# Paired-field transposes with a ring of gather slots, DMA-placed field operands, and part of the weight residual work moved to GpSimd

A Trainium2 kernel in raw Bass, reviewed for correctness before it was run.

## The reference

~~~python
import numpy as np
import jax
import jax.numpy as jnp
def _softmax(x, axis=-1):
    return jax.nn.softmax(x, axis=axis)
def _gelu(x):
    return jax.nn.gelu(x, approximate=True)
def _silu(x):
    return jax.nn.silu(x)
def _sigmoid(x):
    return jax.nn.sigmoid(x)
def _layernorm(x, axis=-1, eps=1e-05):
    m = jnp.mean(x, axis=axis, keepdims=True)
    v = jnp.var(x, axis=axis, keepdims=True)
    return (x - m) / jnp.sqrt(v + eps)
def _scatter_add(tgt, idx, src, axis=0):
    return tgt.at[idx].add(src)
def _segment_sum(src, seg, n):
    return jax.ops.segment_sum(src, seg, n)
kernel_name = 'mk_dlrm_tower_d1_rec_r8_53db66'
def setup_inputs(seed: int=0):
    np.random.seed(seed)
    _w = jnp.asarray
    def _rec_inputs():
        import jax
        import jax.numpy as jnp
        _tk = jax.random.key(seed)
        dense_ctx = jax.random.normal(jax.random.fold_in(_tk, 190), (512, 16), jnp.float32)
        ids = jnp.stack([jax.random.randint(jax.random.fold_in(_tk, 200 + f), (512,), 0, v, jnp.int32) for f, v in enumerate([1000, 125000, 1000, 125000, 125000, 1250, 1000, 1250, 1000, 1000, 1250, 1000, 12500, 1250, 12500, 1250, 1250, 12500, 1250, 12500, 1000, 1250, 12500, 12500, 1000, 1000, 1000, 1250, 1250, 1250, 1000, 12500])], axis=1)
        tbl_0 = 0.05 * jax.random.normal(jax.random.fold_in(_tk, 500 + 0), (1000, 64), jnp.float32)
        tbl_1 = 0.05 * jax.random.normal(jax.random.fold_in(_tk, 500 + 1), (125000, 64), jnp.float32)
        tbl_2 = 0.05 * jax.random.normal(jax.random.fold_in(_tk, 500 + 2), (1000, 64), jnp.float32)
        tbl_3 = 0.05 * jax.random.normal(jax.random.fold_in(_tk, 500 + 3), (125000, 64), jnp.float32)
        tbl_4 = 0.05 * jax.random.normal(jax.random.fold_in(_tk, 500 + 4), (125000, 64), jnp.float32)
        tbl_5 = 0.05 * jax.random.normal(jax.random.fold_in(_tk, 500 + 5), (1250, 64), jnp.float32)
        tbl_6 = 0.05 * jax.random.normal(jax.random.fold_in(_tk, 500 + 6), (1000, 64), jnp.float32)
        tbl_7 = 0.05 * jax.random.normal(jax.random.fold_in(_tk, 500 + 7), (1250, 64), jnp.float32)
        tbl_8 = 0.05 * jax.random.normal(jax.random.fold_in(_tk, 500 + 8), (1000, 64), jnp.float32)
        tbl_9 = 0.05 * jax.random.normal(jax.random.fold_in(_tk, 500 + 9), (1000, 64), jnp.float32)
        tbl_10 = 0.05 * jax.random.normal(jax.random.fold_in(_tk, 500 + 10), (1250, 64), jnp.float32)
        tbl_11 = 0.05 * jax.random.normal(jax.random.fold_in(_tk, 500 + 11), (1000, 64), jnp.float32)
        tbl_12 = 0.05 * jax.random.normal(jax.random.fold_in(_tk, 500 + 12), (12500, 64), jnp.float32)
        tbl_13 = 0.05 * jax.random.normal(jax.random.fold_in(_tk, 500 + 13), (1250, 64), jnp.float32)
        tbl_14 = 0.05 * jax.random.normal(jax.random.fold_in(_tk, 500 + 14), (12500, 64), jnp.float32)
        tbl_15 = 0.05 * jax.random.normal(jax.random.fold_in(_tk, 500 + 15), (1250, 64), jnp.float32)
        tbl_16 = 0.05 * jax.random.normal(jax.random.fold_in(_tk, 500 + 16), (1250, 64), jnp.float32)
        tbl_17 = 0.05 * jax.random.normal(jax.random.fold_in(_tk, 500 + 17), (12500, 64), jnp.float32)
        tbl_18 = 0.05 * jax.random.normal(jax.random.fold_in(_tk, 500 + 18), (1250, 64), jnp.float32)
        tbl_19 = 0.05 * jax.random.normal(jax.random.fold_in(_tk, 500 + 19), (12500, 64), jnp.float32)
        tbl_20 = 0.05 * jax.random.normal(jax.random.fold_in(_tk, 500 + 20), (1000, 64), jnp.float32)
        tbl_21 = 0.05 * jax.random.normal(jax.random.fold_in(_tk, 500 + 21), (1250, 64), jnp.float32)
        tbl_22 = 0.05 * jax.random.normal(jax.random.fold_in(_tk, 500 + 22), (12500, 64), jnp.float32)
        tbl_23 = 0.05 * jax.random.normal(jax.random.fold_in(_tk, 500 + 23), (12500, 64), jnp.float32)
        tbl_24 = 0.05 * jax.random.normal(jax.random.fold_in(_tk, 500 + 24), (1000, 64), jnp.float32)
        tbl_25 = 0.05 * jax.random.normal(jax.random.fold_in(_tk, 500 + 25), (1000, 64), jnp.float32)
        tbl_26 = 0.05 * jax.random.normal(jax.random.fold_in(_tk, 500 + 26), (1000, 64), jnp.float32)
        tbl_27 = 0.05 * jax.random.normal(jax.random.fold_in(_tk, 500 + 27), (1250, 64), jnp.float32)
        tbl_28 = 0.05 * jax.random.normal(jax.random.fold_in(_tk, 500 + 28), (1250, 64), jnp.float32)
        tbl_29 = 0.05 * jax.random.normal(jax.random.fold_in(_tk, 500 + 29), (1250, 64), jnp.float32)
        tbl_30 = 0.05 * jax.random.normal(jax.random.fold_in(_tk, 500 + 30), (1000, 64), jnp.float32)
        tbl_31 = 0.05 * jax.random.normal(jax.random.fold_in(_tk, 500 + 31), (12500, 64), jnp.float32)
        _rk = jax.random.fold_in(_tk, 7)
        W_top1 = 0.0441942 * jax.random.normal(jax.random.fold_in(_tk, 801), (512, 512), jnp.float32)
        W_top2 = 0.0441942 * jax.random.normal(jax.random.fold_in(_tk, 802), (512, 256), jnp.float32)
        W_top3 = 0.0625 * jax.random.normal(jax.random.fold_in(_tk, 803), (256, 1), jnp.float32)
        b_top1 = jnp.zeros((512,), jnp.float32)
        b_top2 = jnp.zeros((256,), jnp.float32)
        return (dense_ctx, ids, tbl_0, tbl_1, tbl_2, tbl_3, tbl_4, tbl_5, tbl_6, tbl_7, tbl_8, tbl_9, tbl_10, tbl_11, tbl_12, tbl_13, tbl_14, tbl_15, tbl_16, tbl_17, tbl_18, tbl_19, tbl_20, tbl_21, tbl_22, tbl_23, tbl_24, tbl_25, tbl_26, tbl_27, tbl_28, tbl_29, tbl_30, tbl_31, W_top1, b_top1, W_top2, b_top2, W_top3)
    dense_ctx, ids, tbl_0, tbl_1, tbl_2, tbl_3, tbl_4, tbl_5, tbl_6, tbl_7, tbl_8, tbl_9, tbl_10, tbl_11, tbl_12, tbl_13, tbl_14, tbl_15, tbl_16, tbl_17, tbl_18, tbl_19, tbl_20, tbl_21, tbl_22, tbl_23, tbl_24, tbl_25, tbl_26, tbl_27, tbl_28, tbl_29, tbl_30, tbl_31, W_top1, b_top1, W_top2, b_top2, W_top3 = _rec_inputs()
    def _L0_rec_setup():
        import jax, jax.numpy as jnp
        import numpy as np
        BATCH = 1024
        NUM_FIELDS = 32
        EMBED_DIM = 64
        NUM_IX = NUM_FIELDS * (NUM_FIELDS - 1) // 2
        key = jax.random.key(seed)
        kx, kk = jax.random.split(key)
        x = jax.random.normal(kx, (BATCH, NUM_FIELDS, EMBED_DIM), dtype=jnp.float32)
        fan = EMBED_DIM + EMBED_DIM
        limit = float(np.sqrt(6.0 / fan))
        kernel = jax.random.uniform(kk, (EMBED_DIM, NUM_IX, EMBED_DIM), dtype=jnp.float32, minval=-limit, maxval=limit)
        return {'x': x, 'kernel': kernel}
    _L0_rec_all = _L0_rec_setup()
    _L0_rec_in = {k: v for k, v in _L0_rec_all.items() if k in ('kernel',)}
    del _L0_rec_all
    return {'dense_ctx': dense_ctx, 'ids': ids, 'tbl_0': tbl_0, 'tbl_1': tbl_1, 'tbl_2': tbl_2, 'tbl_3': tbl_3, 'tbl_4': tbl_4, 'tbl_5': tbl_5, 'tbl_6': tbl_6, 'tbl_7': tbl_7, 'tbl_8': tbl_8, 'tbl_9': tbl_9, 'tbl_10': tbl_10, 'tbl_11': tbl_11, 'tbl_12': tbl_12, 'tbl_13': tbl_13, 'tbl_14': tbl_14, 'tbl_15': tbl_15, 'tbl_16': tbl_16, 'tbl_17': tbl_17, 'tbl_18': tbl_18, 'tbl_19': tbl_19, 'tbl_20': tbl_20, 'tbl_21': tbl_21, 'tbl_22': tbl_22, 'tbl_23': tbl_23, 'tbl_24': tbl_24, 'tbl_25': tbl_25, 'tbl_26': tbl_26, 'tbl_27': tbl_27, 'tbl_28': tbl_28, 'tbl_29': tbl_29, 'tbl_30': tbl_30, 'tbl_31': tbl_31, 'W_top1': W_top1, 'b_top1': b_top1, 'W_top2': W_top2, 'b_top2': b_top2, 'W_top3': W_top3, 'L0_rec_kernel': _L0_rec_in['kernel']}
def reference(dense_ctx, ids, tbl_0, tbl_1, tbl_2, tbl_3, tbl_4, tbl_5, tbl_6, tbl_7, tbl_8, tbl_9, tbl_10, tbl_11, tbl_12, tbl_13, tbl_14, tbl_15, tbl_16, tbl_17, tbl_18, tbl_19, tbl_20, tbl_21, tbl_22, tbl_23, tbl_24, tbl_25, tbl_26, tbl_27, tbl_28, tbl_29, tbl_30, tbl_31, W_top1, b_top1, W_top2, b_top2, W_top3, L0_rec_kernel):
    import jax
    import jax.numpy as jnp
    def _L0_rec_ref(x, kernel):
        import jax, jax.numpy as jnp
        import numpy as np
        BATCH = 1024
        NUM_FIELDS = 32
        EMBED_DIM = 64
        NUM_IX = NUM_FIELDS * (NUM_FIELDS - 1) // 2
        num_fields = x.shape[1]
        row, col = np.triu_indices(num_fields, k=1)
        p = x[:, row]
        q = x[:, col]
        out = jnp.einsum('bni,oni,bno->bn', p, kernel, q)
        return out
    e = jnp.stack([tbl_0[ids[:, 0]], tbl_1[ids[:, 1]], tbl_2[ids[:, 2]], tbl_3[ids[:, 3]], tbl_4[ids[:, 4]], tbl_5[ids[:, 5]], tbl_6[ids[:, 6]], tbl_7[ids[:, 7]], tbl_8[ids[:, 8]], tbl_9[ids[:, 9]], tbl_10[ids[:, 10]], tbl_11[ids[:, 11]], tbl_12[ids[:, 12]], tbl_13[ids[:, 13]], tbl_14[ids[:, 14]], tbl_15[ids[:, 15]], tbl_16[ids[:, 16]], tbl_17[ids[:, 17]], tbl_18[ids[:, 18]], tbl_19[ids[:, 19]], tbl_20[ids[:, 20]], tbl_21[ids[:, 21]], tbl_22[ids[:, 22]], tbl_23[ids[:, 23]], tbl_24[ids[:, 24]], tbl_25[ids[:, 25]], tbl_26[ids[:, 26]], tbl_27[ids[:, 27]], tbl_28[ids[:, 28]], tbl_29[ids[:, 29]], tbl_30[ids[:, 30]], tbl_31[ids[:, 31]]], axis=1)
    z = _L0_rec_ref(e, L0_rec_kernel)
    z = z.reshape(z.shape[0], -1)
    h = jnp.concatenate([z, dense_ctx], axis=1)
    h = jnp.maximum(h @ W_top1 + b_top1, 0.0)
    h = jnp.maximum(h @ W_top2 + b_top2, 0.0)
    y = h @ W_top3
    return y
_drawn_inputs = setup_inputs
def setup_inputs(seed=0):
    import zlib
    import numpy as np
    out = dict(_drawn_inputs(seed))
    spreads = {'b_top1': (0.0, 0.1), 'b_top2': (0.0, 0.1)}
    factors = {'tbl_0': 2.78, 'tbl_17': 2.683}
    for name, (base, spread) in spreads.items():
        noise = np.random.default_rng([zlib.crc32(name.encode()), seed]).standard_normal(out[name].shape)
        drawn = base * np.exp(spread * noise) if base else spread * noise
        out[name] = jnp.asarray(drawn.astype(out[name].dtype))
    for name, factor in factors.items():
        out[name] = (out[name] * factor).astype(out[name].dtype)
    return out
~~~

## The kernel before

This version passed the check below.

~~~python
import numpy as np
import concourse.bass as bass
from concourse import mybir
from contextlib import ExitStack
B, F, D = 512, 32, 64
P = 128
BT = B // P
NK = F // 2
DENSE, H1, H2 = 16, 512, 256
TILES = [(k, j) for k in range(NK) for j in range(k + 1)]
FIRST = [k * (k + 1) // 2 for k in range(NK + 1)]
NT = len(TILES)
TG = 4
NG = NT // TG
GW = TG * P
W_SLOTS = 4
RAW_SLOTS = 3
P_SLOTS = 4
X_SLOTS = 4
UNITS_PER_BANK = 64
LAST_BANK = 3
def z_units():
    out, u = [], 0
    for k, j in TILES:
        if j == k:
            out.append([(1, LAST_BANK, k % 4, 24 + k // 4)])
            continue
        units = []
        for side in range(2):
            w = u % UNITS_PER_BANK
            units.append((side, u // UNITS_PER_BANK, w % 4, 2 * (w // 4)))
            u += 1
        out.append(units)
    return out
Z_UNITS = z_units()
LAST_TILE = {(q, grp): m for m in range(NT) for _, q, grp, _ in Z_UNITS[m]}
BANK_FULL = [max(LAST_TILE[q, grp] for grp in range(4)) + 1 for q in range(LAST_BANK + 1)]
def lead(k):
    return 0 if k < 6 else 3
def plan():
    weights = [[] for _ in range(NT + 1)]
    fields = [[] for _ in range(NT + 1)]
    banks = [[] for _ in range(NT + 1)]
    for g in range(NG):
        weights[max(0, TG * (g - W_SLOTS + 1) + 1)].append(g)
    for k in range(NK):
        fields[FIRST[k] - lead(k)] += [2 * k, 2 * k + 1]
    for q in range(LAST_BANK):
        banks[BANK_FULL[q] + 3].append(q)
    return weights, fields, banks
WEIGHTS_AT, FIELDS_AT, BANKS_AT = plan()
def tower(nc, ids, tables, kp, w1, b1, w2, b2, w3, dense_t, ident, ones, dense_sel, out):
    f32, f32r, i32 = mybir.dt.float32, mybir.dt.float32r, mybir.dt.int32
    ALU, ACT = mybir.AluOpType, mybir.ActivationFunctionType
    with ExitStack() as ctx:
        def sb(name, shape, dt=f32):
            return ctx.enter_context(nc.sbuf_tensor(name, shape, dt))
        def pb(name, shape):
            return ctx.enter_context(nc.psum_tensor(name, shape, f32))
        def sem(name):
            return ctx.enter_context(nc.semaphore(name))
        idx = sb("idx", [P, BT, F], i32)
        rows = sb("rows", [P, F, BT, 2, D])
        ident_sb = sb("ident_sb", [P, P])
        ones_sb = sb("ones_sb", [P, 62])
        dense_sel_sb = sb("dense_sel_sb", [DENSE, 4, 32])
        dense_sb = sb("dense_sb", [DENSE, B])
        x = sb("x", [P, X_SLOTS, 2, B], f32r)
        e_pair = sb("e_pair", [P, NK, B])
        raw = sb("raw", [P, RAW_SLOTS, 2, GW])
        k_high = sb("k_high", [P, 2, GW], f32r)
        k_low = sb("k_low", [P, 2, GW], f32r)
        w_a = sb("w_a", [P, W_SLOTS, GW], f32r)
        w_b = sb("w_b", [P, W_SLOTS, GW], f32r)
        prod = sb("prod", [P, P_SLOTS, 2, B])
        z = sb("z", [P, 4, B])
        w1_sb = sb("w1_sb", [P, 4, H1])
        w2_sb = sb("w2_sb", [P, H1 // P, H2])
        w3_sb = sb("w3_sb", [P, H2 // P])
        b1_sb = sb("b1_sb", [P, H1 // P])
        b2_sb = sb("b2_sb", [P, H2 // P])
        h1 = sb("h1", [P, H1 // P, B])
        h2 = sb("h2", [P, H2 // P, B])
        y = sb("y", [1, B])
        u_ps = pb("u_ps", [P, 2, 2, B])
        t_ps = pb("t_ps", [P, 2, B])
        z_ps = pb("z_ps", [P, B])
        z_last_ps = pb("z_last_ps", [P, B])
        h1_ps = u_ps[:].rearrange("p a b n -> p (a b) n")
        ids_in = sem("ids_in")
        consts_in = sem("consts_in")
        mlp_in = sem("mlp_in")
        gathered = [sem(f"gathered_{c}") for c in range(F)]
        raw_in = [sem(f"raw_in_{s}") for s in range(RAW_SLOTS)]
        low_placed = [sem(f"low_placed_{s}") for s in range(W_SLOTS)]
        k_high_done = sem("k_high_done")
        k_low_done = sem("k_low_done")
        high_placed = sem("high_placed")
        doubled = sem("doubled")
        transposed = sem("transposed")
        e_done = sem("e_done")
        x_done = sem("x_done")
        u_done = sem("u_done")
        prod_done = sem("prod_done")
        summed = sem("summed")
        bank_out = sem("bank_out")
        h1_acc = sem("h1_acc")
        h1_done = sem("h1_done")
        h2_acc = sem("h2_acc")
        h2_done = sem("h2_done")
        y_acc = sem("y_acc")
        y_done = sem("y_done")
        stored = sem("stored")
        block = ctx.enter_context(nc.Block())
        @block.sync
        def _(sp):
            sp.dma_start(idx[:], ids.rearrange("(t p) f -> p t f", p=P)).then_inc(ids_in, 16)
            def load_raw(n):
                if n >= RAW_SLOTS:
                    sp.wait_ge(k_low_done, 2 * (n - RAW_SLOTS) + 2)
                    sp.wait_ge(high_placed, 2 * (n - RAW_SLOTS) + 2)
                sp.dma_start(raw[:, n % RAW_SLOTS, :, :].rearrange("p a n -> p (a n)"),
                             kp[:, 2 * GW * n:2 * GW * (n + 1)]).then_inc(raw_in[n % RAW_SLOTS], 16)
            load_raw(0)
            sp.dma_start(ident_sb[:], ident).then_inc(consts_in, 16)
            sp.dma_start(ones_sb[:], ones).then_inc(consts_in, 16)
            sp.dma_start(dense_sel_sb[:], dense_sel).then_inc(consts_in, 16)
            sp.dma_start(dense_sb[:], dense_t).then_inc(consts_in, 16)
            for n in range(1, RAW_SLOTS):
                load_raw(n)
            for g in range(NG):
                slot = g % W_SLOTS
                if g >= W_SLOTS:
                    sp.wait_ge(u_done, TG * (g - W_SLOTS + 1))
                sp.wait_ge(k_low_done, g + 1)
                sp.dma_start(w_a[D:P, slot, :].bitcast(f32), k_low[0:D, g % 2, :].bitcast(f32)).then_inc(low_placed[slot], 16)
                sp.dma_start(w_b[0:D, slot, :].bitcast(f32), k_low[D:P, g % 2, :].bitcast(f32)).then_inc(low_placed[slot], 16)
                if g % 2 == 1 and g // 2 + RAW_SLOTS < NG // 2:
                    load_raw(g // 2 + RAW_SLOTS)
                if g == W_SLOTS:
                    sp.dma_start(w1_sb[:], w1.rearrange("(q p) n -> p q n", p=P)).then_inc(mlp_in, 16)
                    sp.dma_start(w2_sb[:], w2.rearrange("(q p) n -> p q n", p=P)).then_inc(mlp_in, 16)
                    sp.dma_start(w3_sb[:], w3).then_inc(mlp_in, 16)
                    sp.dma_start(b1_sb[:], b1).then_inc(mlp_in, 16)
                    sp.dma_start(b2_sb[:], b2).then_inc(mlp_in, 16)
            sp.wait_ge(y_done, 1)
            sp.dma_start(out, y[:]).then_inc(stored, 16)
            sp.wait_ge(stored, 16)
        @block.gpsimd
        def _(pool):
            pool.wait_ge(ids_in, 16)
            for c in range(F):
                for t in range(BT):
                    nc.gpsimd.indirect_dma_start(
                        out=rows[:, c, t, 0, :], out_offset=None, in_=tables[c],
                        in_offset=bass.IndirectOffsetOnAxis(ap=idx[:, t, c:c + 1], axis=0),
                    ).then_inc(gathered[c], 16)
        @block.scalar
        def _(act):
            def split_weights(g):
                load = g // 2
                act.wait_ge(raw_in[load % RAW_SLOTS], 16 * (load // RAW_SLOTS + 1))
                src = raw[:, load % RAW_SLOTS, g % 2, :]
                if g >= 2:
                    act.wait_ge(k_low_done, g - 1)
                nc.scalar.copy(k_high[:, g % 2, :], src).then_inc(k_high_done, 1)
                slot = g % W_SLOTS
                if g >= W_SLOTS:
                    act.wait_ge(u_done, TG * (g - W_SLOTS + 1))
                nc.scalar.copy(w_a[0:D, slot, :], src[0:D])
                nc.scalar.copy(w_b[D:P, slot, :], src[D:P]).then_inc(high_placed, 1)
            def double_field(c):
                act.wait_ge(gathered[c], 16 * BT)
                nc.scalar.copy(rows[:, c, :, 1, :], rows[:, c, :, 0, :]).then_inc(doubled, 1)
            def split_field(c):
                k = c // 2
                if k >= 2:
                    act.wait_ge(u_done, FIRST[k - 1])
                act.wait_ge(transposed, c + 1)
                nc.scalar.copy(x[:, c % X_SLOTS, 0, :], t_ps[:, c % 2, :])
                half = slice(0, D) if c % 2 == 0 else slice(D, P)
                nc.scalar.copy(e_pair[half, k, :], t_ps[half, c % 2, :]).then_inc(e_done, 1)
            for m in range(NT + 1):
                for g in WEIGHTS_AT[m]:
                    split_weights(g)
                for c in FIELDS_AT[m]:
                    double_field(c)
                for c in FIELDS_AT[m]:
                    split_field(c)
                for q in BANKS_AT[m]:
                    act.wait_ge(summed, BANK_FULL[q])
                    nc.scalar.copy(z[:, q, :], z_ps[:]).then_inc(bank_out, 1)
            act.wait_ge(summed, NT)
            nc.scalar.copy(z[:, LAST_BANK, :], z_last_ps[:]).then_inc(bank_out, 1)
            act.wait_ge(mlp_in, 5 * 16)
            for n in range(H1 // P):
                act.wait_ge(h1_acc, n + 1)
                nc.scalar.activation(h1[:, n, :], h1_ps[:, n, :], ACT.Relu,
                                     bias=b1_sb[:, n:n + 1]).then_inc(h1_done, 1)
            for n in range(H2 // P):
                act.wait_ge(h2_acc, n + 1)
                nc.scalar.activation(h2[:, n, :], t_ps[:, n, :], ACT.Relu,
                                     bias=b2_sb[:, n:n + 1]).then_inc(h2_done, 1)
            act.wait_ge(y_acc, 1)
            nc.scalar.copy(y[:], z_ps[0:1, :]).then_inc(y_done, 1)
        @block.vector
        def _(dve):
            def weights_low(g):
                load = g // 2
                dve.wait_ge(k_high_done, g + 1)
                if g >= 2:
                    dve.wait_ge(low_placed[(g - 2) % W_SLOTS], 32 * ((g - 2) // W_SLOTS + 1))
                nc.vector.tensor_tensor(k_low[:, g % 2, :], raw[:, load % RAW_SLOTS, g % 2, :],
                                        k_high[:, g % 2, :], ALU.subtract).then_inc(k_low_done, 1)
            def field_low(c):
                dve.wait_ge(e_done, c + 1)
                nc.vector.tensor_tensor(x[:, c % X_SLOTS, 1, :], t_ps[:, c % 2, :],
                                        x[:, c % X_SLOTS, 0, :], ALU.subtract).then_inc(x_done, 1)
            for m, (k, j) in enumerate(TILES):
                for g in WEIGHTS_AT[m]:
                    weights_low(g)
                for c in FIELDS_AT[m]:
                    field_low(c)
                dve.wait_ge(u_done, m + 1)
                if m >= P_SLOTS:
                    dve.wait_ge(summed, m - P_SLOTS + 1)
                if j == k:
                    dve.wait_ge(e_done, 2 * (k + 1))
                    nc.vector.tensor_tensor(prod[:, m % P_SLOTS, 1, :], u_ps[:, m % 2, 1, :],
                                            e_pair[:, j, :], ALU.mult).then_inc(prod_done, 1)
                else:
                    nc.vector.tensor_tensor(prod[:, m % P_SLOTS, :, :], u_ps[:, m % 2, :, :],
                                            e_pair[:, j:j + 1, :].broadcast_to([P, 2, B]),
                                            ALU.mult).then_inc(prod_done, 1)
        @block.tensor
        def _(pe):
            def transpose_field(c):
                pe.wait_ge(doubled, c + 1)
                if c >= 2:
                    pe.wait_ge(x_done, c - 1)
                    pe.wait_ge(e_done, c - 1)
                for t in range(BT):
                    last = nc.tensor.transpose(t_ps[:, c % 2, t * P:(t + 1) * P],
                                               rows[:, c, t, :, :].rearrange("p a d -> p (a d)"), ident_sb[:])
                last.then_inc(transposed, 1)
            def multiply(m):
                k, j = TILES[m]
                g, slot = m // TG, m // TG % W_SLOTS
                if j == 0:
                    pe.wait_ge(x_done, 2 * (k + 1))
                pe.wait_ge(high_placed, g + 1)
                pe.wait_ge(low_placed[slot], 32 * (g // W_SLOTS + 1))
                if m >= 2:
                    pe.wait_ge(prod_done, m - 1)
                cols = slice(m % TG * P, (m % TG + 1) * P)
                for side in ((1,) if j == k else (0, 1)):
                    w = (w_a, w_b)[side]
                    for part in range(2):
                        last = nc.tensor.matmul(u_ps[:, m % 2, side, :], w[:, slot, cols],
                                                x[:, (2 * k + side) % X_SLOTS, part, :],
                                                start=part == 0, stop=part == 1)
                last.then_inc(u_done, 1)
            def sum_tile(m):
                pe.wait_ge(prod_done, m + 1)
                for side, q, grp, row in Z_UNITS[m]:
                    if q == LAST_BANK:
                        dst, start, stop = z_last_ps, False, m == LAST_TILE[q, grp]
                    else:
                        dst, start, stop = z_ps, row == 0, m == LAST_TILE[q, grp]
                        if start and q > 0:
                            pe.wait_ge(bank_out, q)
                    last = nc.tensor.matmul(dst[32 * grp:32 * grp + 32, :], ones_sb[:, 30 - row:62 - row],
                                            prod[:, m % P_SLOTS, side, :], start=start, stop=stop)
                last.then_inc(summed, 1)
            def h1_part(q, n):
                return nc.tensor.matmul(h1_ps[:, n, :], w1_sb[:, q, n * P:(n + 1) * P], z[:, q, :],
                                        start=q == 0, stop=q == 3)
            pe.wait_ge(consts_in, 4 * 16)
            for grp in range(4):
                nc.tensor.matmul(z_last_ps[32 * grp:32 * grp + 32, :], dense_sel_sb[:, grp, :], dense_sb[:],
                                 start=True, stop=False)
            for m in range(NT):
                for c in FIELDS_AT[m]:
                    transpose_field(c)
                multiply(m)
                if m % 2 == 1 and m > 1:
                    sum_tile(m - 3)
                    sum_tile(m - 2)
            pe.wait_ge(mlp_in, 5 * 16)
            pe.wait_ge(bank_out, LAST_BANK)
            pe.wait_ge(prod_done, NT - 1)
            for n in range(2):
                for q in range(LAST_BANK):
                    h1_part(q, n)
            sum_tile(NT - 2)
            sum_tile(NT - 1)
            for n in range(2, H1 // P):
                for q in range(LAST_BANK):
                    h1_part(q, n)
            pe.wait_ge(bank_out, LAST_BANK + 1)
            for n in range(H1 // P):
                h1_part(LAST_BANK, n).then_inc(h1_acc, 1)
            for q in range(H1 // P):
                pe.wait_ge(h1_done, q + 1)
                for n in range(H2 // P):
                    last = nc.tensor.matmul(t_ps[:, n, :], w2_sb[:, q, n * P:(n + 1) * P], h1[:, q, :],
                                            start=q == 0, stop=q == H1 // P - 1)
                    if q == H1 // P - 1:
                        last.then_inc(h2_acc, 1)
            for n in range(H2 // P):
                pe.wait_ge(h2_done, n + 1)
                last = nc.tensor.matmul(z_ps[0:1, :], w3_sb[:, n:n + 1], h2[:, n, :],
                                        start=n == 0, stop=n == H2 // P - 1)
            last.then_inc(y_acc, 1)
    return nc
def pair_index(r, c):
    return r * F - r * (r + 1) // 2 + c - r - 1
def z_rows():
    at = -np.ones(4 * P, np.int64)
    for (k, j), units in zip(TILES, Z_UNITS):
        for side, q, grp, row in units:
            for r in range(2 * j, min(2 * j + 2, 2 * k + side)):
                at[q * P + 32 * grp + row + r - 2 * j] = pair_index(r, 2 * k + side)
    for d in range(DENSE):
        at[LAST_BANK * P + 32 * (d // 4) + 28 + d % 4] = F * (F - 1) // 2 + d
    return at
def pack_weights(k3):
    packed = np.zeros((2, D, NT, 2, D), k3.dtype)
    for m, (k, j) in enumerate(TILES):
        for side in range(2):
            for r in range(2 * j, min(2 * j + 2, 2 * k + side)):
                packed[side, :, m, r - 2 * j, :] = k3[:, pair_index(r, 2 * k + side), :]
    return packed.reshape(P, NT * P)
def kernel(**inputs):
    import concourse.bacc as bacc
    from concourse.bass_utils import run_bass_kernel_spmd
    given = {n: np.ascontiguousarray(a) for n, a in inputs.items()}
    w1 = given["W_top1"]
    at = z_rows()
    w1_rows = np.zeros((4 * P, H1), w1.dtype)
    w1_rows[at >= 0] = w1[at[at >= 0]]
    ones = np.zeros((P, 62), np.float32)
    ones[:D, 30] = 1
    ones[D:, 31] = 1
    dense_sel = np.zeros((DENSE, 4, 32), np.float32)
    for d in range(DENSE):
        dense_sel[d, d // 4, 28 + d % 4] = 1
    arrays = {"ids": given["ids"]}
    for c in range(F):
        arrays[f"tbl_{c}"] = given[f"tbl_{c}"]
    arrays |= {
        "kp": pack_weights(given["L0_rec_kernel"]),
        "w1": w1_rows,
        "b1": np.ascontiguousarray(given["b_top1"].reshape(H1 // P, P).T),
        "w2": given["W_top2"],
        "b2": np.ascontiguousarray(given["b_top2"].reshape(H2 // P, P).T),
        "w3": np.ascontiguousarray(given["W_top3"].reshape(H2 // P, P).T),
        "dense_t": np.ascontiguousarray(given["dense_ctx"].T),
        "ident": np.eye(P, dtype=np.float32),
        "ones": ones,
        "dense_sel": dense_sel,
    }
    nc = bacc.Bacc("TRN2", target_bir_lowering=False, num_devices=1)
    ap = {n: nc.dram_tensor(f"in_{n}", a.shape, mybir.dt.from_np(a.dtype), kind="ExternalInput").ap()
          for n, a in arrays.items()}
    out = nc.dram_tensor("out_y", (1, B), mybir.dt.float32, kind="ExternalOutput").ap()
    tables = [ap.pop(f"tbl_{c}") for c in range(F)]
    tower(nc, ap.pop("ids"), tables, **ap, out=out)
    result = run_bass_kernel_spmd(nc, [{f"in_{n}": a for n, a in arrays.items()}], core_ids=[0])
    return np.asarray(result.results[0]["out_y"]).reshape(B, 1)
~~~

## The change

Two fields of a pair are gathered side by side, so one set of four transposes yields both and the ScalarE doubling copy disappears. The transposed pair is split once into a high and a low part in `e_split`. SP DMAs then copy each field into both partition halves of `x`. The gather buffer shrinks to five slots, and GpSimd computes the low part of weight groups 12 to 33 between its gathers to relieve VectorE.

~~~diff
--- before.py
+++ after.py
@@ -15,9 +15,11 @@
 GW = TG * P
 W_SLOTS = 4
 RAW_SLOTS = 3
 P_SLOTS = 4
-X_SLOTS = 4
+X_SLOTS = 2
+ROW_SLOTS = 5
+DVE_GROUPS = 12
 UNITS_PER_BANK = 64
 LAST_BANK = 3
 def z_units():
     out, u = [], 0
@@ -43,13 +45,20 @@
     banks = [[] for _ in range(NT + 1)]
     for g in range(NG):
         weights[max(0, TG * (g - W_SLOTS + 1) + 1)].append(g)
     for k in range(NK):
-        fields[FIRST[k] - lead(k)] += [2 * k, 2 * k + 1]
+        fields[FIRST[k] - lead(k)].append(k)
     for q in range(LAST_BANK):
         banks[BANK_FULL[q] + 3].append(q)
     return weights, fields, banks
 WEIGHTS_AT, FIELDS_AT, BANKS_AT = plan()
+def pool_groups():
+    after = [[] for _ in range(NK)]
+    for g in range(DVE_GROUPS, NG):
+        k = next((k for k in range(NK) if FIRST[max(k - 1, 0)] > TG * (g - W_SLOTS + 1)), NK - 1)
+        after[k].append(g)
+    return after
+POOL_GROUPS_AFTER = pool_groups()
 def tower(nc, ids, tables, kp, w1, b1, w2, b2, w3, dense_t, ident, ones, dense_sel, out):
     f32, f32r, i32 = mybir.dt.float32, mybir.dt.float32r, mybir.dt.int32
     ALU, ACT = mybir.AluOpType, mybir.ActivationFunctionType
     with ExitStack() as ctx:
@@ -59,14 +68,15 @@
             return ctx.enter_context(nc.psum_tensor(name, shape, f32))
         def sem(name):
             return ctx.enter_context(nc.semaphore(name))
         idx = sb("idx", [P, BT, F], i32)
-        rows = sb("rows", [P, F, BT, 2, D])
+        rows = sb("rows", [P, ROW_SLOTS, BT, 2, D])
         ident_sb = sb("ident_sb", [P, P])
         ones_sb = sb("ones_sb", [P, 62])
         dense_sel_sb = sb("dense_sel_sb", [DENSE, 4, 32])
         dense_sb = sb("dense_sb", [DENSE, B])
-        x = sb("x", [P, X_SLOTS, 2, B], f32r)
+        e_split = sb("e_split", [P, 2, 2, B], f32r)
+        x = sb("x", [P, X_SLOTS, 2, 2, B], f32r)
         e_pair = sb("e_pair", [P, NK, B])
         raw = sb("raw", [P, RAW_SLOTS, 2, GW])
         k_high = sb("k_high", [P, 2, GW], f32r)
         k_low = sb("k_low", [P, 2, GW], f32r)
@@ -89,18 +99,19 @@
         h1_ps = u_ps[:].rearrange("p a b n -> p (a b) n")
         ids_in = sem("ids_in")
         consts_in = sem("consts_in")
         mlp_in = sem("mlp_in")
-        gathered = [sem(f"gathered_{c}") for c in range(F)]
+        gathered = [sem(f"gathered_{k}") for k in range(NK)]
         raw_in = [sem(f"raw_in_{s}") for s in range(RAW_SLOTS)]
         low_placed = [sem(f"low_placed_{s}") for s in range(W_SLOTS)]
         k_high_done = sem("k_high_done")
-        k_low_done = sem("k_low_done")
+        k_low_dve = sem("k_low_dve")
+        k_low_pool = sem("k_low_pool")
         high_placed = sem("high_placed")
-        doubled = sem("doubled")
         transposed = sem("transposed")
         e_done = sem("e_done")
-        x_done = sem("x_done")
+        e_low_done = sem("e_low_done")
+        x_placed = [sem(f"x_placed_{s}") for s in range(X_SLOTS)]
         u_done = sem("u_done")
         prod_done = sem("prod_done")
         summed = sem("summed")
         bank_out = sem("bank_out")
@@ -111,15 +122,26 @@
         y_acc = sem("y_acc")
         y_done = sem("y_done")
         stored = sem("stored")
         block = ctx.enter_context(nc.Block())
+        def k_low_done(g):
+            return k_low_dve if g < DVE_GROUPS else k_low_pool
+        def k_low_count(g):
+            return g + 1 if g < DVE_GROUPS else g + 1 - DVE_GROUPS
+        def weights_low(engine, arith, g):
+            engine.wait_ge(k_high_done, g + 1)
+            if g >= 2:
+                engine.wait_ge(low_placed[(g - 2) % W_SLOTS], 32 * ((g - 2) // W_SLOTS + 1))
+            arith.tensor_tensor(k_low[:, g % 2, :], raw[:, g // 2 % RAW_SLOTS, g % 2, :],
+                                k_high[:, g % 2, :], ALU.subtract).then_inc(k_low_done(g), 1)
         @block.sync
         def _(sp):
             sp.dma_start(idx[:], ids.rearrange("(t p) f -> p t f", p=P)).then_inc(ids_in, 16)
             def load_raw(n):
                 if n >= RAW_SLOTS:
-                    sp.wait_ge(k_low_done, 2 * (n - RAW_SLOTS) + 2)
-                    sp.wait_ge(high_placed, 2 * (n - RAW_SLOTS) + 2)
+                    last = 2 * (n - RAW_SLOTS) + 1
+                    sp.wait_ge(k_low_done(last), k_low_count(last))
+                    sp.wait_ge(high_placed, last + 1)
                 sp.dma_start(raw[:, n % RAW_SLOTS, :, :].rearrange("p a n -> p (a n)"),
                              kp[:, 2 * GW * n:2 * GW * (n + 1)]).then_inc(raw_in[n % RAW_SLOTS], 16)
             load_raw(0)
             sp.dma_start(ident_sb[:], ident).then_inc(consts_in, 16)
@@ -127,18 +149,34 @@
             sp.dma_start(dense_sel_sb[:], dense_sel).then_inc(consts_in, 16)
             sp.dma_start(dense_sb[:], dense_t).then_inc(consts_in, 16)
             for n in range(1, RAW_SLOTS):
                 load_raw(n)
-            for g in range(NG):
+            def place_weights(g):
                 slot = g % W_SLOTS
                 if g >= W_SLOTS:
                     sp.wait_ge(u_done, TG * (g - W_SLOTS + 1))
-                sp.wait_ge(k_low_done, g + 1)
-                sp.dma_start(w_a[D:P, slot, :].bitcast(f32), k_low[0:D, g % 2, :].bitcast(f32)).then_inc(low_placed[slot], 16)
-                sp.dma_start(w_b[0:D, slot, :].bitcast(f32), k_low[D:P, g % 2, :].bitcast(f32)).then_inc(low_placed[slot], 16)
+                sp.wait_ge(k_low_done(g), k_low_count(g))
+                sp.dma_start(w_a[D:P, slot, :].bitcast(f32),
+                             k_low[0:D, g % 2, :].bitcast(f32)).then_inc(low_placed[slot], 16)
+                sp.dma_start(w_b[0:D, slot, :].bitcast(f32),
+                             k_low[D:P, g % 2, :].bitcast(f32)).then_inc(low_placed[slot], 16)
                 if g % 2 == 1 and g // 2 + RAW_SLOTS < NG // 2:
                     load_raw(g // 2 + RAW_SLOTS)
-                if g == W_SLOTS:
+            def place_fields(k):
+                slot = k % X_SLOTS
+                if k >= X_SLOTS:
+                    sp.wait_ge(u_done, FIRST[k - X_SLOTS + 1])
+                sp.wait_ge(e_low_done, k + 1)
+                for half in (slice(0, D), slice(D, P)):
+                    for side, own in enumerate((slice(0, D), slice(D, P))):
+                        sp.dma_start(x[half, slot, side, :, :].bitcast(f32),
+                                     e_split[own, k % 2, :, :].bitcast(f32)).then_inc(x_placed[slot], 16)
+            for m in range(NT):
+                for g in WEIGHTS_AT[m]:
+                    place_weights(g)
+                for k in FIELDS_AT[m]:
+                    place_fields(k)
+                if m == 8:
                     sp.dma_start(w1_sb[:], w1.rearrange("(q p) n -> p q n", p=P)).then_inc(mlp_in, 16)
                     sp.dma_start(w2_sb[:], w2.rearrange("(q p) n -> p q n", p=P)).then_inc(mlp_in, 16)
                     sp.dma_start(w3_sb[:], w3).then_inc(mlp_in, 16)
                     sp.dma_start(b1_sb[:], b1).then_inc(mlp_in, 16)
@@ -148,46 +186,44 @@
             sp.wait_ge(stored, 16)
         @block.gpsimd
         def _(pool):
             pool.wait_ge(ids_in, 16)
-            for c in range(F):
-                for t in range(BT):
-                    nc.gpsimd.indirect_dma_start(
-                        out=rows[:, c, t, 0, :], out_offset=None, in_=tables[c],
-                        in_offset=bass.IndirectOffsetOnAxis(ap=idx[:, t, c:c + 1], axis=0),
-                    ).then_inc(gathered[c], 16)
+            for k in range(NK):
+                if k >= ROW_SLOTS:
+                    pool.wait_ge(transposed, k - ROW_SLOTS + 1)
+                for c in (2 * k, 2 * k + 1):
+                    for t in range(BT):
+                        nc.gpsimd.indirect_dma_start(
+                            out=rows[:, k % ROW_SLOTS, t, c % 2, :], out_offset=None, in_=tables[c],
+                            in_offset=bass.IndirectOffsetOnAxis(ap=idx[:, t, c:c + 1], axis=0),
+                        ).then_inc(gathered[k], 16)
+                for g in POOL_GROUPS_AFTER[k]:
+                    weights_low(pool, nc.gpsimd, g)
         @block.scalar
         def _(act):
             def split_weights(g):
                 load = g // 2
                 act.wait_ge(raw_in[load % RAW_SLOTS], 16 * (load // RAW_SLOTS + 1))
                 src = raw[:, load % RAW_SLOTS, g % 2, :]
                 if g >= 2:
-                    act.wait_ge(k_low_done, g - 1)
+                    act.wait_ge(k_low_done(g - 2), k_low_count(g - 2))
                 nc.scalar.copy(k_high[:, g % 2, :], src).then_inc(k_high_done, 1)
                 slot = g % W_SLOTS
                 if g >= W_SLOTS:
                     act.wait_ge(u_done, TG * (g - W_SLOTS + 1))
                 nc.scalar.copy(w_a[0:D, slot, :], src[0:D])
                 nc.scalar.copy(w_b[D:P, slot, :], src[D:P]).then_inc(high_placed, 1)
-            def double_field(c):
-                act.wait_ge(gathered[c], 16 * BT)
-                nc.scalar.copy(rows[:, c, :, 1, :], rows[:, c, :, 0, :]).then_inc(doubled, 1)
-            def split_field(c):
-                k = c // 2
+            def split_fields(k):
                 if k >= 2:
-                    act.wait_ge(u_done, FIRST[k - 1])
-                act.wait_ge(transposed, c + 1)
-                nc.scalar.copy(x[:, c % X_SLOTS, 0, :], t_ps[:, c % 2, :])
-                half = slice(0, D) if c % 2 == 0 else slice(D, P)
-                nc.scalar.copy(e_pair[half, k, :], t_ps[half, c % 2, :]).then_inc(e_done, 1)
+                    act.wait_ge(x_placed[(k - 2) % X_SLOTS], 64 * ((k - 2) // X_SLOTS + 1))
+                act.wait_ge(transposed, k + 1)
+                nc.scalar.copy(e_split[:, k % 2, 0, :], t_ps[:, k % 2, :])
+                nc.scalar.copy(e_pair[:, k, :], t_ps[:, k % 2, :]).then_inc(e_done, 1)
             for m in range(NT + 1):
                 for g in WEIGHTS_AT[m]:
                     split_weights(g)
-                for c in FIELDS_AT[m]:
-                    double_field(c)
-                for c in FIELDS_AT[m]:
-                    split_field(c)
+                for k in FIELDS_AT[m]:
+                    split_fields(k)
                 for q in BANKS_AT[m]:
                     act.wait_ge(summed, BANK_FULL[q])
                     nc.scalar.copy(z[:, q, :], z_ps[:]).then_inc(bank_out, 1)
             act.wait_ge(summed, NT)
@@ -204,51 +240,45 @@
             act.wait_ge(y_acc, 1)
             nc.scalar.copy(y[:], z_ps[0:1, :]).then_inc(y_done, 1)
         @block.vector
         def _(dve):
-            def weights_low(g):
-                load = g // 2
-                dve.wait_ge(k_high_done, g + 1)
-                if g >= 2:
-                    dve.wait_ge(low_placed[(g - 2) % W_SLOTS], 32 * ((g - 2) // W_SLOTS + 1))
-                nc.vector.tensor_tensor(k_low[:, g % 2, :], raw[:, load % RAW_SLOTS, g % 2, :],
-                                        k_high[:, g % 2, :], ALU.subtract).then_inc(k_low_done, 1)
-            def field_low(c):
-                dve.wait_ge(e_done, c + 1)
-                nc.vector.tensor_tensor(x[:, c % X_SLOTS, 1, :], t_ps[:, c % 2, :],
-                                        x[:, c % X_SLOTS, 0, :], ALU.subtract).then_inc(x_done, 1)
+            def fields_low(k):
+                dve.wait_ge(e_done, k + 1)
+                nc.vector.tensor_tensor(e_split[:, k % 2, 1, :], e_pair[:, k, :], e_split[:, k % 2, 0, :],
+                                        ALU.subtract).then_inc(e_low_done, 1)
             for m, (k, j) in enumerate(TILES):
                 for g in WEIGHTS_AT[m]:
-                    weights_low(g)
-                for c in FIELDS_AT[m]:
-                    field_low(c)
+                    if g < DVE_GROUPS:
+                        weights_low(dve, nc.vector, g)
+                for b in FIELDS_AT[m]:
+                    fields_low(b)
                 dve.wait_ge(u_done, m + 1)
                 if m >= P_SLOTS:
                     dve.wait_ge(summed, m - P_SLOTS + 1)
                 if j == k:
-                    dve.wait_ge(e_done, 2 * (k + 1))
+                    dve.wait_ge(e_done, k + 1)
                     nc.vector.tensor_tensor(prod[:, m % P_SLOTS, 1, :], u_ps[:, m % 2, 1, :],
                                             e_pair[:, j, :], ALU.mult).then_inc(prod_done, 1)
                 else:
                     nc.vector.tensor_tensor(prod[:, m % P_SLOTS, :, :], u_ps[:, m % 2, :, :],
                                             e_pair[:, j:j + 1, :].broadcast_to([P, 2, B]),
                                             ALU.mult).then_inc(prod_done, 1)
         @block.tensor
         def _(pe):
-            def transpose_field(c):
-                pe.wait_ge(doubled, c + 1)
-                if c >= 2:
-                    pe.wait_ge(x_done, c - 1)
-                    pe.wait_ge(e_done, c - 1)
+            def transpose_fields(k):
+                pe.wait_ge(gathered[k], 2 * BT * 16)
+                if k >= 2:
+                    pe.wait_ge(e_done, k - 1)
                 for t in range(BT):
-                    last = nc.tensor.transpose(t_ps[:, c % 2, t * P:(t + 1) * P],
-                                               rows[:, c, t, :, :].rearrange("p a d -> p (a d)"), ident_sb[:])
+                    last = nc.tensor.transpose(t_ps[:, k % 2, t * P:(t + 1) * P],
+                                               rows[:, k % ROW_SLOTS, t, :, :].rearrange("p a d -> p (a d)"),
+                                               ident_sb[:])
                 last.then_inc(transposed, 1)
             def multiply(m):
                 k, j = TILES[m]
                 g, slot = m // TG, m // TG % W_SLOTS
                 if j == 0:
-                    pe.wait_ge(x_done, 2 * (k + 1))
+                    pe.wait_ge(x_placed[k % X_SLOTS], 64 * (k // X_SLOTS + 1))
                 pe.wait_ge(high_placed, g + 1)
                 pe.wait_ge(low_placed[slot], 32 * (g // W_SLOTS + 1))
                 if m >= 2:
                     pe.wait_ge(prod_done, m - 1)
@@ -256,9 +286,9 @@
                 for side in ((1,) if j == k else (0, 1)):
                     w = (w_a, w_b)[side]
                     for part in range(2):
                         last = nc.tensor.matmul(u_ps[:, m % 2, side, :], w[:, slot, cols],
-                                                x[:, (2 * k + side) % X_SLOTS, part, :],
+                                                x[:, k % X_SLOTS, side, part, :],
                                                 start=part == 0, stop=part == 1)
                 last.then_inc(u_done, 1)
             def sum_tile(m):
                 pe.wait_ge(prod_done, m + 1)
@@ -279,10 +309,10 @@
             for grp in range(4):
                 nc.tensor.matmul(z_last_ps[32 * grp:32 * grp + 32, :], dense_sel_sb[:, grp, :], dense_sb[:],
                                  start=True, stop=False)
             for m in range(NT):
-                for c in FIELDS_AT[m]:
-                    transpose_field(c)
+                for k in FIELDS_AT[m]:
+                    transpose_fields(k)
                 multiply(m)
                 if m % 2 == 1 and m > 1:
                     sum_tile(m - 3)
                     sum_tile(m - 2)
~~~

## The check

The check is the build for the chip, then a run in the instruction-level simulator with its race detector on. The run must end, and the outputs must be finite and agree with the reference within bounds. The ways it can end:

A. it passes
B. a data race: two accesses to the same memory (SBUF, PSUM or DRAM) that nothing orders, a PSUM bank conflict among them
C. a semaphore race: a wait that different increments can meet, or an increment or clear that is not ordered with a wait and can change what the wait sees
D. deadlock or hang: instructions wait on each other for ever, whether the build finds the cycle, the simulator stops, or the run times out
E. NaN or inf turns up in an output or on the way
F. wrong values: finite, but they differ from the reference by more than the check allows
G. a read of memory that was never written or still holds another tile's data, or an access out of bounds
H. the build refuses the kernel: no space, an operand or instruction that the hardware rules do not allow, or a check of the builder such as low-precision accumulation
I. the chip stops the program with an error

## The review, before the run

**Pool stream (highest risk).** GpSimd now mixes gathers with subtractions, so a late gather could sit behind a group that needs that gather.
- `pool_groups()` gives groups 12–14 after k=10, 15–16 after 11, 17–19 after 12, 20–22 after 13, 23–25 after 14 and 26–33 after 15.
- ScalarE produces `k_high` for group g at step 4(g-3)+1. The last group of each batch is at steps 45, 53, 65, 77, 89 and 121.
- The first pair not yet gathered at those points is 11, 12, 13, 14, 15 and none. Those pairs are transposed at steps 63, 75, 88, 102 and 117, always later than the batch.
- The gather wait `transposed >= k - ROW_SLOTS + 1` asks for pair k-5, which is far behind. For example, gather 15 needs pair 10, transposed at step 52. No cycle was found.

**`rows` ring.** Slot k%5 is read by the transposes of k-5, and the `transposed` wait covers them. Eight gathers of 16 give 128, and PE waits `2 * BT * 16` = 128. Both columns `c % 2` are written for every t, so no transpose reads an unwritten byte.

**`t_ps`.** Bank k%2 is rewritten after `e_done >= k - 1`, which means both ScalarE copies of pair k-2 are done. VectorE no longer reads this PSUM tensor.

**`e_split`.**
- ScalarE rewrites slot k%2 after `x_placed[(k-2)%2] >= 64*((k-2)//2+1)`, which is all four DMAs of pair k-2.
- VectorE writes the low part after `e_done >= k+1`, so it inherits that order.
- SP reads after `e_low_done >= k+1`, which also implies the high copy.

**`x`.**
- The four DMAs cover two halves times two sides, disjoint and complete. Both halves hold field 2k+side, as the doubled transpose gave before.
- Reuse waits `u_done >= FIRST[k-1]`, the last tile of pair k-2.
- PE waits `64 * (k // X_SLOTS + 1)`. DMAs for k+2 cannot start until k is fully placed and used, so no partial count from a later trip can satisfy a wait.

**`k_low`, `k_high` and `raw` across the handover.**
- Group 12 overwrites the slot of group 10 after `low_placed[2] >= 96`. Group 13 follows group 11 after `low_placed[3] >= 96`.
- The DMA page of the Trainium skill says only the full count means the data has landed. 96 is the full count for three groups of two DMAs.
- ScalarE at g=12 and 13 waits on the VectorE counts 11 and 12. At g=14 it waits on Pool count 1.
- `load_raw` waits on the odd group of a pair. Since 12 is even, no pair straddles the two semaphores.
- The GPSIMD page warns that consecutive Pool instructions are no barrier between its cores. Here no Pool subtraction reads Pool compute output, and rewrites of a slot pass through a DMA semaphore.

**SP order.** Step 0 places groups 0–2, then pair 0, which PE needs for tile 0. Each `place_weights(g)` waits for at most 4(g-3) tiles, one below its own step. `place_fields(k)` needs `u_done` only up to the end of pair k-2, plus `e_low_done`, which VectorE reaches without pair k's tiles. Neither waits on a later placement.

**Bank evacuations.** Banks fill at 40, 75 and 110, so ScalarE drains them at 43, 78 and 113. At PE step 77, `sum_tile(75)` starts bank 2 and waits for the drain at 78. No field step falls between, and group 22 at 77 needs 76 tiles and Pool's group 20. This closes.

**Values and space.** `e_pair` is an fp32 copy of the transpose, so `e_pair - e_split` equals the old PSUM subtraction. Both SBUF inputs start at partition 0. `rows` falls from 64 KiB to 10 KiB per partition, `x` stays at 16 KiB, and `e_split` adds 8 KiB.

**Least trusted.** `nc.gpsimd.tensor_tensor` with float32r operands is new on this engine, and `x` is now written only by DMAs through `.bitcast(f32)`. The bitcast DMA already fed half of `w_a` and `w_b`, and all Pool operands are in SBUF, so a refusal looks unlikely.

Chances: A 88%, B 3%, C 1%, D 3%, E 0.5%, F 1%, G 0.5%, H 2.5%, I 0.5%.

Forecast: A

## The result

The version passed the check.

## Why

The earlier version passed the check and so did this one. No run with a part left out is shown, so the account below rests on the code and the counts, and every slip named here was not run.

**GpSimd order.** GpSimd now runs gathers and subtractions in one stream, so a gather placed behind a subtraction that needs it would stop everything.
- `pool_groups()` puts groups 12–14 after pair 10, 15–16 after 11, 17–19 after 12, 20–22 after 13, 23–25 after 14 and 26–33 after 15.
- ScalarE makes `k_high` for group g at step 4(g-3)+1. The batches that precede a further gather end at steps 45, 53, 65, 77 and 89.
- The pairs gathered next are transposed at steps 63, 75, 88, 102 and 117, which is later each time.
- A slip would be to put groups 26–33 ahead of the gather of pair 15. ScalarE meets `act.wait_ge(transposed, k + 1)` for pair 15 at step 117, and it copies `k_high` for group 33 at step 121. GpSimd would reach group 33 before gather 15, and would wait for that copy while ScalarE waited for the gather. That is a deadlock.

**`rows` ring.** The slot of pair k last held pair k-5, and `pool.wait_ge(transposed, k - ROW_SLOTS + 1)` waits for its transposes. Eight gathers of 16 make the 128 in `pe.wait_ge(gathered[k], 2 * BT * 16)`. A wait for half of that would let PE read while gathers were still landing.

**`e_split`.** The high slot is rewritten only after `64 * ((k - 2) // X_SLOTS + 1)` on `x_placed`. That is all four DMAs of pair k-2, and SP issued them after `e_low_done`. VectorE has therefore finished reading too.

**`x`.** The four DMAs cover two partition halves times two sides, without overlap. Reuse waits for `u_done` at `FIRST[k - X_SLOTS + 1]`, which counts every tile through pair k-2. One pair less in that index would not by itself allow an overwrite, because SP also waits for `e_low_done`, and VectorE reaches `fields_low(k)` only after `u_done` has counted every tile before step `FIRST[k] - lead(k)`, which is never below `FIRST[k - 1]`.

**Handover of the weight residual.**
- Group 12 reuses the `k_low` slot of group 10 and waits for 96 on `low_placed[2]`, the full count for groups 2, 6 and 10. Group 13 does the same on `low_placed[3]`.
- `k_low_count` restarts at 1 for group 12, so ScalarE at group 14 waits for GpSimd count 1.
- Keeping `g + 1` for GpSimd groups would ask for counts it had not reached, and the kernel would stop.

**`t_ps`.** PE rewrites bank k%2 after `e_done` reaches k-1, when both ScalarE reads of pair k-2 are done. `fields_low` now takes `e_pair` from SBUF, so the old wait on VectorE is rightly gone.

**Values.** `e_pair` is an fp32 copy of the same transpose that `e_split` rounds, so the residual is the one formed from PSUM before.

The pass shows that the build accepted the GpSimd subtraction on float32r operands. It gives neither the numerical margin nor the speed.

## On a chip

The pass leaves timing open: the SBUF page of the Trainium skill says a VectorE instruction with two SBUF inputs contends with a GpSimd instruction that reads SBUF, and `fields_low` and the GpSimd `weights_low` now fit that description. Whether the chip rounds float32r copies and subtracts them on GpSimd exactly as the simulator does is settled by nothing shown.

## The review in hindsight

The forecast was right. The step that weighed most was the comparison in the Pool stream paragraph, batch ends at 45, 53, 65, 77 and 89 against transposes of the next pair at 63, 75, 88, 102 and 117. That closed one new way for the instruction streams to block each other. The SP order paragraph took up another, the field placements that now share SP's stream with the weight placements.

The handover was also counted and not merely noted: 96 on `low_placed`, the restart at GpSimd count 1, and 12 being even so that no raw load straddles the two semaphores. The doubt about the float32r operands on GpSimd was a point the code could not close, and the pass removed it for the build and the simulator.

The bank paragraph works out only the drain at step 78. The drain at step 43 has the same shape: `sum_tile(40)` opens bank 1 at PE step 43, ScalarE needs 40 sums, and those were issued by PE step 41. The omission cost nothing.

## What to carry to other kernels

When work is moved into an engine's stream that also issues loads, list for each wait the step at which its producer runs, and compare it with the step that needs the next load in the same stream. When a count is split between two engines, restart the count with the new semaphore and check the first two trips that reuse a slot across the handover. Where several DMAs share a semaphore, wait for the full sum, because the DMA page of the Trainium skill says a smaller value does not tell which bytes have landed, and check that no DMA of a later trip can add to the count before that wait is met.
